# A change to a kernel

A Trainium2 kernel in Tile for eight cores. Each change is traced through the code before it is run; then its result is given, and at the end why.

## The inputs

From the reference program:

~~~python
kernel_name = 'mk_sandwich_d1_jaxref_r4_ddfb4d'
~~~

The reference program's inputs, by name, type and shape, before any split over the cores:

~~~text
L0_attn_hidden_states: bfloat16 [16, 512, 256]
L0_attn_ln_gamma: bfloat16 [256]
L0_attn_ln_beta: bfloat16 [256]
L0_attn_W_qkv: bfloat16 [768, 256]
L0_attn_b_qkv: bfloat16 [768]
L0_attn_W_out: bfloat16 [256, 256]
L0_attn_b_out: bfloat16 [256]
L0_ffn_router_kernel_DE: bfloat16 [256, 8]
L0_ffn_kernel_gating_EDF: bfloat16 [8, 256, 512]
L0_ffn_kernel_up_EDF: bfloat16 [8, 256, 512]
L0_ffn_kernel_down_EFD: bfloat16 [8, 512, 256]
~~~

## The kernel

This version passes the check below. Parts that the changes do not touch are left out, as marked.

~~~python
from contextlib import ExitStack
import concourse.bass as bass
from concourse import mybir
from concourse.masks import make_identity, make_upper_triangular
F = mybir.ActivationFunctionType
A = mybir.AluOpType
BF = mybir.dt.bfloat16
F32 = mybir.dt.float32
I32 = mybir.dt.int32
X = mybir.AxisListType.X
ET = mybir.EngineType
PSUM = bass.MemoryType.PSUM
CAP = 128
SLOTS = 8 * CAP
EPS = 1e-5
WARM = 10
QKV = 12
SAFE = 310.0
def input_shard_spec():
    return {"L0_attn_hidden_states": (("core_a", "core_b", "hbm"), None, None)}
def rsqrt(nc, pool, v, n, name):
    y = pool.tile([128, n], F32, name=name + "_y")
    t = pool.tile([128, n], F32, name=name + "_t")
    nc.vector.tensor_scalar(y[:].bitcast(I32), v.bitcast(I32), -0.5, float(0x5F3759DF), A.mult, A.add)
    for _ in range(2):
        nc.vector.tensor_tensor(t[:], y[:], y[:], A.mult)
        nc.vector.scalar_tensor_tensor(t[:], t[:], -0.5, v, A.mult, A.mult)
        nc.vector.scalar_tensor_tensor(y[:], t[:], 1.5, y[:], A.add, A.mult)
    return y
U = "step of a chain on one engine"
def wait(n, brief=()):
    for _ in range(n):
        yield
        if brief and brief[0]:
            return
def weave(streams):
    left = [[iter(s), n, 0] for s, n in streams]
    while left:
        one = min(left, key=lambda z: (z[2] + 1) / z[1])
        try:
            next(one[0])
            one[2] += 1
        except StopIteration:
            left.remove(one)
def kernel(tc, ins, outs):
    nc = tc.nc
    x_in = ins["L0_attn_hidden_states"]
    out = outs[0]
    with ExitStack() as es:
        cst = es.enter_context(tc.tile_pool(name="cst", bufs=1))
        wk = es.enter_context(tc.tile_pool(name="wk", bufs=2))
        pp = es.enter_context(tc.tile_pool(name="pp", bufs=1, space=PSUM))
        def ps(tag, bufs, shape, dt=F32):
            return pp.tile(shape, dt, tag=tag, bufs=bufs, name=tag)
        def rot(shape, dt=F32):
            n = 1
            for k in shape[1:]:
                n *= k
            w = 1024 if dt == F32 else 2048
            whole = ps("s", 3, [128, w], dt)
            t = whole[:, 0:n]
            if len(shape) == 3:
                t = t.rearrange("p (a b) -> p a b", a=shape[1])
            elif len(shape) == 4:
                t = t.rearrange("p (a b c) -> p a b c", a=shape[1], b=shape[2])
            return t
        sbig = rot
        ctp = lambda shape, dt=F32: ps("ct", 1, shape, dt)
        yp = lambda shape, dt=F32: ps("y", 1, shape, dt)
        start = ExitStack()
        start.enter_context(tc.manual_schedule(engines={ET.PE, ET.Activation, ET.DVE}))
        x = cst.tile([128, 8, 256], BF, name="x")
        xf = x_in.rearrange("b s h -> (b s) h").rearrange("(i p j) h -> p i j h", p=128, j=2)
        wq = cst.tile([128, 6, 256], BF, name="wq")
# ... lines 75 to 78 left out
        idb = cst.tile([128, 128], BF, name="idb")
        make_identity(nc, idb[:])
        io = cst.tile([128, 1], I32, name="io")
        nc.gpsimd.iota(io[:], pattern=[[0, 1]], base=0, channel_multiplier=1)
        idf = cst.tile([128, 128], F32, name="idf")
        make_identity(nc, idf[:])
        ones = cst.tile([1, 128], BF, name="ones")
        nc.gpsimd.memset(ones[:], 1.0)
        gb = cst.tile([128, 2, 2], BF, name="gb")
        bqp = cst.tile([128, 8], BF, name="bqp")
        bv = cst.tile([128, 2], BF, name="bv")
        rt = cst.tile([128, 2, 8], BF, name="rt")
        bo = cst.tile([1, 256], BF, name="bo")
        nc.vector.memset(bqp[:], 0.0)
        bqv = ins["L0_attn_b_qkv"]
        with nc.allow_non_contiguous_dma(reason="small vectors"):
            nc.scalar.dma_start(out=gb[:, 0, :], in_=ins["L0_attn_ln_gamma"].rearrange("(c p) -> p c", p=128))
            nc.scalar.dma_start(out=gb[:, 1, :], in_=ins["L0_attn_ln_beta"].rearrange("(c p) -> p c", p=128))
            for g in range(4):
# ... lines 98 to 100 left out
                )
            nc.gpsimd.dma_start(out=bv[:], in_=bqv[512:768].rearrange("(c p) -> p c", p=128))
            nc.gpsimd.dma_start(out=rt[:], in_=ins["L0_ffn_router_kernel_DE"].rearrange("(c p) e -> p c e", p=128))
        nc.gpsimd.dma_start(out=bo[:], in_=ins["L0_attn_b_out"][None, :])
        wo = cst.tile([128, 2, 256], BF, name="wo")
        nc.sync.dma_start(out=wo[:], in_=ins["L0_attn_W_out"].rearrange("(t p) h -> p t h", p=128))
        wg = cst.tile([128, 8, 2, 512], BF, name="wg")
        wu = cst.tile([128, 8, 2, 512], BF, name="wu")
        wd = cst.tile([128, 8, 4, 256], BF, name="wd")
# ... lines 110 to 113 left out
        io2 = cst.tile([128, 1], I32, name="io2")
        nc.vector.tensor_single_scalar(io2[:], io[:], 31, A.bitwise_and)
        bko = cst.tile([128, 1], F32, name="bko")
        nc.vector.tensor_scalar(bko[:], io2[:], 16.0, None, A.is_equal)
        grp = cst.tile([128, 1], I32, name="grp")
        nc.vector.tensor_single_scalar(grp[:], io[:], 5, A.arith_shift_right)
        low = cst.tile([128, 1], F32, name="low")
        nc.vector.tensor_scalar(low[:], io2[:], 16.0, None, A.is_lt)
        sel = cst.tile([128, 32], BF, name="sel")
# ... lines 123 to 125 left out
        zero = cst.tile([128, 256], BF, name="zero")
        nc.gpsimd.memset(zero[:], 0.0)
        upper = cst.tile([128, 128], BF, name="upper")
        make_upper_triangular(nc, upper[:], 1.0, diag=False)
        onesq = cst.tile([128, 128], BF, name="onesq")
        nc.gpsimd.memset(onesq[:], 1.0)
        iot8 = cst.tile([128, 8], F32, name="iot8")
        nc.gpsimd.iota(iot8[:], pattern=[[1, 8]], base=0, channel_multiplier=0, allow_small_or_imprecise_dtypes=True)
        iotm = cst.tile([128, 128], BF, name="iotm")
        nc.gpsimd.iota(iotm[:], pattern=[[1, 128]], base=-256, channel_multiplier=0, allow_small_or_imprecise_dtypes=True)
        ebase = cst.tile([128, 2, 8], BF, name="ebase")
        for q in range(2):
            nc.gpsimd.tensor_scalar_mul(ebase[:, q, :], iot8[:], CAP / 128)
        inb = cst.tile([128, 4], F32, name="inb")
        for g in range(4):
            nc.vector.tensor_scalar(inb[:, g : g + 1], grp[:], float(g), None, A.is_equal)
        gbf = cst.tile([128, 2, 2], F32, name="gbf")
        nc.gpsimd.tensor_copy(gbf[:], gb[:])
        bqf = cst.tile([128, 8], F32, name="bqf")
        nc.gpsimd.tensor_copy(bqf[:], bqp[:])
        rtf = cst.tile([128, 2, 8], F32, name="rtf")
        nc.gpsimd.tensor_copy(rtf[:], rt[:])
        nc.gpsimd.tensor_scalar(bqf[:, 4:8], bqf[:, 4:8], bko[:, 0:1], None, A.add)
        wT = cst.tile([128, 2, 8, 4, 32], BF, name="wT")
        nc.vector.memset(wT[:, :, :, :, 16:32], 0.0)
        wvT = cst.tile([128, 2, 256], BF, name="wvT")
        woT = cst.tile([128, 2, 256], BF, name="woT")
        QM = [cst.tile([128, 4, 4, 512], BF, name=f"QM{b}") for b in range(2)]
        KT = cst.tile([128, 4, 1024], BF, name="KT")
        va = cst.tile([128, 8, 16, 32], BF, name="va")
        nc.gpsimd.memset(va[:, :, :, 17:32], 0.0)
        nc.gpsimd.memset(va[:, :, :, 16:17], 1.0)
        for c in range(2):
            p = sbig([128, 6, 128], BF)
# ... lines 160 to 166 left out
            nc.scalar.activation(wvT[:, c, :].rearrange("p (o s) -> p o s", o=2), p[:, 4:6, :], F.Copy)
        warm = ctp([128, 512])
        for _ in range(WARM):
            nc.tensor.matmul(warm[:], wT[:, 0, 0].rearrange("p g s -> p (g s)"), wT[:, 0, 0:4].rearrange("p t g s -> p (t g s)"), start=True, stop=True)
        st = cst.tile([128, 8, 6], F32, name="st")
        mv = cst.tile([128, 8, 2], F32, name="mv")
        xn = cst.tile([128, 8, 256], BF, name="xn")
        xa = cst.tile([128, 8, 256], F32, name="xa")
        xnT = cst.tile([128, 2, 1024], BF, name="xnT")
        btot = cst.tile([128, 256], F32, name="btot")
        flags = cst.tile([1, 8], I32, name="flags")
        qk2 = cst.tile([1, 2], F32, name="qk2")
        xs = [nc.dram_tensor(f"xs{i}", [SLOTS, 256], BF).ap() for i in range(4)]
        yd = [nc.dram_tensor(f"yd{i}", [SLOTS, 256], BF).ap() for i in range(3)]
# ... lines 181 to 184 left out
        nrs = cst.tile([128, 8], F32, name="nrs")
        def ln1(b):
            t0 = 4 * b
            for t in range(t0, t0 + 4):
                nc.vector.bn_stats(st[:, t, :], x[:, t, :])
            for t in range(t0, t0 + 4):
                nc.vector.bn_aggr(mv[:, t, :], st[:, t, :])
            ve = cst.tile([128, 4], F32, name=f"ve{b}")
            nc.vector.tensor_scalar(ve[:], mv[:, t0 : t0 + 4, 1], 1.0 + EPS, EPS * EPS, A.mult, A.add)
            r12 = rsqrt(nc, cst, ve[:], 4, f"r12{b}")
            for i in range(4):
                t = t0 + i
                nc.vector.tensor_scalar(xn[:, t, :], x[:, t, :], mv[:, t, 0:1], r12[:, i : i + 1], A.subtract, A.mult)
        def xa_of(b):
            v1 = cst.tile([128, 4], F32, name=f"v1{b}")
            nc.vector.tensor_scalar_add(v1[:], mv[:, 4 * b : 4 * b + 4, 1], EPS)
            r1 = rsqrt(nc, cst, v1[:], 4, f"r1{b}")
            for i in range(4):
                t = 4 * b + i
                nc.gpsimd.tensor_scalar(xa[:, t, :], x[:, t, :], mv[:, t, 0:1], r1[:, i : i + 1], A.subtract, A.mult)
                nc.gpsimd.tensor_tensor(xa[:, t, :], xa[:, t, :], btot[:], A.add)
        def qkv(b):
            sl = slice(512 * b, 512 * b + 512)
# ... lines 208 to 215 left out
            mm = wk.tile([128, 2], F32, name="mm")
            late = []
            now_ = 512 if b else 256
            qs = wk.tile([128, 2, SLOTS], BF, name="xT", bufs=2)[:].rearrange("p c (t q) -> p (c t) q", t=2)
            for k in range(2):
                nqk = yp([128, 512])
                for t in range(4):
                    p = rot([128, 512])
# ... lines 224 to 229 left out
                    sq = wk.tile([128, 512], BF, name=("sq", "qt")[t % 2])
                    bias = bqf[:, 4 * k + t : 4 * k + t + 1]
                    if k == 0:
                        nc.scalar.activation(qs[:, t, :], p[:], F.Identity, bias=bias)
                        for g in range(4):
                            nc.vector.tensor_scalar_mul(QM[b][:, t, g, 0:now_], qs[:, t, 0:now_], inb[:, g : g + 1])
                        (nc.vector, nc.gpsimd)[b == 0].tensor_tensor(sq[:], qs[:, t, :], qs[:, t, :], A.mult)
                    else:
                        nc.vector.tensor_scalar_add(KT[:, t, sl], p[:], bias)
                        nc.scalar.activation(sq[:], p[:], F.Square, bias=bias)
                    def norm(t=t, k=k, sq=sq, nqk=nqk):
                        nc.tensor.matmul(nqk[32 * t : 32 * t + 32, :], sel[:], sq[:], start=True, stop=True, tile_position=(0, 32 * t))
                        if t == 3:
                            nc.vector.tensor_reduce(mm[:, k : k + 1], nqk[:], X, A.max)
                    late.append(norm)
                    yield
            for kp in range(2):
                p = rot([128, 2, 256])
                for j in range(2):
                    kt = 2 * kp + j
                    for c in range(2):
                        nc.tensor.matmul(
                            p[:, j, :], xnT[:, c, 512 * b + 128 * kt : 512 * b + 128 * kt + 128], wvT[:, c, :],
                            start=(c == 0), stop=(c == 1), skip_group_check=True,
                        )
                if late:
# ... lines 256 to 270 left out
        def guard(flag, parts):
            unsafe = nc.values_load(
                flags[0:1, flag : flag + 1], engines=[ET.PE, ET.DVE, ET.Activation, ET.Pool, ET.SP], min_val=0, max_val=1
            )
            with tc.If(unsafe > 0):
                nm = wk.tile([128, 4, 128], BF, name="nm", bufs=1)
                nc.vector.memset(nm[:], 0.0)
                for b, qa, qb in parts:
                    with tc.For_i(0, 4) as t, tc.For_i(qa, qb, 128) as q0:
                        kt = KT[:, bass.ds(t, 1), 512 * b : 512 * b + 512].rearrange("p a k -> p (a k)")
                        for h in range(2):
                            for g in range(2):
                                p = (ctp, yp)[g]([128, 512])
                                qm = QM[b][:, bass.ds(t, 1), 2 * h + g, bass.ds(q0, 128)].rearrange("p a q -> p (a q)")
                                nc.tensor.matmul(p[:], qm, kt, start=True, stop=True)
                                col = 32 * (2 * h + g) + 16
                                nc.vector.tensor_reduce(nm[:, 2 * h + g, col : col + 1], p[:], X, A.max, negate=True)
                        pt = ctp([128, 4, 128], BF)
                        for g in range(4):
                            nc.tensor.transpose(pt[:, g, :], nm[:, g, :], idb[:])
                        qm = QM[b][:, bass.ds(t, 1), :, bass.ds(q0, 128)].rearrange("p a g q -> p (a g) q")
                        nc.vector.tensor_tensor(qm, qm, pt[:], A.add)
# ... lines 293 to 296 left out
        def ptile():
            return wk.tile([128, 1024], BF, name="pt", bufs=6)
        def tiles(i):
            b, q0 = blocks[i]
            return slice(4 * b + q0 // 128, 4 * b + q0 // 128 + 2)
        def attn(i):
# ... lines 303 to 305 left out
            cts = wk.tile([128, 4, 256], BF, name="cts", bufs=1)[:, :, 0:nq]
            pend = []
            ct = None
            def av(t):
                for kc in range(4):
                    for g in range(4):
                        nc.tensor.matmul(
                            ct[32 * g : 32 * g + 32, t % 2, :],
                            va[:, 4 * b + kc, 4 * t + g, :],
                            pend[kc // kk][:, kc % kk, g, :],
                            start=(kc == 0 and t % 2 == 0),
                            stop=(kc == 3),
                            skip_group_check=True,
                            tile_position=(0, 32 * g),
                        )
# ... lines 321 to 323 left out
            for t in range(4):
                for kp in range(4 // kk):
                    s = sbig([128, kk, 4, nq])
                    for kc in range(kk):
                        k0 = 512 * b + 128 * (kp * kk + kc)
                        for h in range(4 // hh):
                            r = slice(hh * h, hh * h + hh)
                            nc.tensor.matmul(
                                s[:, kc, r, :], KT[:, t, k0 : k0 + 128], QM[b][:, t, r, q0 : q0 + nq], start=True, stop=True
                            )
                    pt = ptile()[:].rearrange("p (k g q) -> p k g q", k=kk, g=4)
                    nc.scalar.activation(pt, s, F.Exp, scale=0.25)
                    pend.append(pt)
                    if kp == (1 if kk == 1 else 0) and t > 0:
                        if t % 2 == 1:
                            ct = ctp([128, 2, nq])
                        av(t - 1)
                    yield
            av(3)
            st8[i] = cts
        def rsqrt_g(v, n, name):
            y = wk.tile([128, n], F32, name=name + "_y")
            t = wk.tile([128, n], F32, name=name + "_t")
# ... lines 347 to 356 left out
        def stats(src, nm, nt):
            m = wk.tile([128, 2, 2], F32, name=nm + "m")
            s6 = wk.tile([128, 2, 6], F32, name=nm + "s")
            for q in range(nt):
                nc.vector.bn_stats(s6[:, q, :], src[:, q, :])
            yield U
            for q in range(nt):
                nc.vector.bn_aggr(m[:, q, :], s6[:, q, :])
            v = wk.tile([128, nt], F32, name=nm + f"v{nt}")
            yield U
            nc.vector.tensor_scalar_add(v[:], m[:, 0:nt, 1], EPS)
            yield U
            r = yield from rsqrt_g(v[:], nt, nm + f"r{nt}")
            return m, r
        def post(i):
            nq, nt, tl = 256, 2, tiles(i)
            cts = st8.pop(i)
            ctx = wk.tile([128, 2, 16, 16], BF, name="ctx", bufs=1)[:, 0:nt]
# ... lines 375 to 380 left out
            rc = wk.tile([128, 2, 16], F32, name="rc", bufs=1)[:, 0:nt]
            nc.vector.reciprocal(rc, p[:, :, :, 16])
            yield U
            nc.vector.tensor_tensor(ctx, p[:, :, :, 0:16], rc.unsqueeze(3).to_broadcast([128, nt, 16, 16]), A.mult)
            yield from wait(2, past)
            p = rot([128, 2, nt, 128], BF)
            for c in range(2):
                for q in range(nt):
                    nc.tensor.transpose(p[:, c, q, :], ctx[:, q, 8 * c : 8 * c + 8, :].rearrange("p h d -> p (h d)"), idb[:])
            cT = wk.tile([128, 2, 2, 128], BF, name="cT", bufs=1)[:, :, 0:nt]
            nc.vector.tensor_copy(cT, p)
            yield from wait(2, past)
            po = rot([128, nt, 256])
            for q in range(nt):
                for c in range(2):
                    nc.tensor.matmul(po[:, q, :], cT[:, c, q, :], woT[:, c, :], start=(c == 0), stop=(c == 1), skip_group_check=True)
            tt_ = wk.tile([128, 2, 256], F32, name="tt_", bufs=1)[:, 0:nt]
            x1b = x1[:, tl, :]
            nc.vector.tensor_tensor(tt_, po, x1b, A.add)
            yield
            m, r = yield from stats(tt_, "la", nt)
            for q in range(nt):
                nc.vector.tensor_scalar(tt_[:, q, :], tt_[:, q, :], m[:, q, 0:1], r[:, q : q + 1], A.subtract, A.mult)
            yield U
            nc.vector.tensor_tensor(x1b, tt_, x[:, tl, :], A.add)
            yield U
            m, r = yield from stats(x1b, "lb", nt)
            xb = gr[i]["xb"][:]
            for q in range(nt):
                nc.gpsimd.tensor_scalar(xb[:, q, :], x1b[:, q, :], m[:, q, 0:1], r[:, q : q + 1], A.subtract, A.mult)
            yield from wait(5, past)
            p = rot([128, 2, nq])
            for q in range(nt):
                for c in range(2):
                    nc.tensor.transpose(p[:, c, 128 * q : 128 * q + 128], x1b[:, q, 128 * c : 128 * c + 128], idf[:])
            xTf = wk.tile([128, 2, 256], F32, name="xTf", bufs=1)[:, :, 0:nq]
            nc.vector.tensor_copy(xTf, p)
            yield from wait(2, past)
            pl = rot([128, nt, 8])
            for q in range(nt):
                for c in range(2):
                    nc.tensor.matmul(
                        pl[:, q, :], xTf[:, c, 128 * q : 128 * q + 128], rtf[:, c, :], start=(c == 0), stop=(c == 1), skip_group_check=True
                    )
            lg = wk.tile([128, 2, 8], F32, name="lg")[:, 0:nt]
            m8 = wk.tile([128, 2, 8], F32, name="m8")[:, 0:nt]
            mi = wk.tile([128, 2, 8], mybir.dt.uint32, name="mi")[:, 0:nt]
# ... lines 428 to 443 left out
            ng = wk.tile([128, 2, 9], F32, name="ng", bufs=1)[:, 0:nt]
            nc.vector.tensor_tensor(ng[:, :, 0:8], lg, m8[:, :, 0:1].to_broadcast([128, nt, 8]), A.subtract)
            nc.vector.tensor_tensor(ng[:, :, 8:9], m8[:, :, 1:2], m8[:, :, 0:1], A.subtract)
            ex = wk.tile([128, 2, 9], F32, name="ex", bufs=1)[:, 0:nt]
            sm = wk.tile([128, 2], F32, name="sm")[:, 0:nt]
# ... lines 449 to 453 left out
            rs = wk.tile([128, 2], F32, name="rs")[:, 0:nt]
            nc.vector.reciprocal(rs, sm)
            yield U
            dd = wk.tile([128, 2], F32, name="dd")[:, 0:nt]
            nc.vector.scalar_tensor_tensor(dd, ex[:, :, 8], 1.0, rs, A.subtract, A.mult)
            yield from wait(2, past)
            ed = wk.tile([128, 2], F32, name="ed")[:, 0:nt]
            nc.scalar.activation(ed, dd, F.Exp)
# ... lines 462 to 472 left out
        def spread(i, o12, w12):
            ow = wk.tile([128, 2, 2, 8], F32, name="ow", bufs=1)
            nc.vector.tensor_tensor(ow[:], o12, w12.unsqueeze(3).to_broadcast([128, 2, 2, 8]), A.mult)
            yield U
            wb = wk.tile([128, 2, 8], BF, name="wb", bufs=1)
            nc.vector.tensor_tensor(wb[:], ow[:, 0], ow[:, 1], A.add)
            yield from wait(2, past)
            gw = gr[i]["gw"]
            p = rot([128, 2, 8, 128], BF)
# ... lines 482 to 484 left out
            back = wk.tile([128, 2, 8, 128], BF, name="back", bufs=2)
# ... lines 486 to 488 left out
            for e in range(8):
                for q in range(2):
                    nc.tensor.matmul(
                        pw[:, e : e + 1], gw[:, q, e, :], wb[:, q, e : e + 1], start=(q == 0), stop=(q == 1), skip_group_check=True
                    )
            gr[i]["ws"] = ws = wk.tile([128, 8], F32, name="ws")
# ... lines 495 to 497 left out
        def route(i, o12):
            g = gr[i]
            sel8 = wk.tile([128, 2, 8], BF, name="sel8")
            nc.vector.tensor_tensor(sel8[:], o12[:, 0], o12[:, 1], A.add)
            yield U
            yield from wait(2, past)
            pc = rot([128, 3, 8])
            based = i < 3
            if based:
                nc.tensor.matmul(pc[:, 0:2, :], onesq[:], ebase[:], start=True, stop=False, skip_group_check=True)
            nc.tensor.matmul(pc[:, 0, :], upper[:], sel8[:, 0, :], start=not based, stop=True, skip_group_check=True)
            nc.tensor.matmul(pc[:, 1, :], onesq[:], sel8[:, 0, :], start=not based, stop=False, skip_group_check=True)
            nc.tensor.matmul(pc[:, 1, :], upper[:], sel8[:, 1, :], start=False, stop=True, skip_group_check=True)
            for q in range(2):
                nc.tensor.matmul(pc[0:1, 2, :], onesq[:, 0:1], sel8[:, q, :], start=(q == 0), stop=(q == 1), skip_group_check=True)
            if based:
                sl_ = wk.tile([128, 2, 2, 8], F32, name="sl_", bufs=1)
                nc.vector.tensor_tensor(sl_[:], o12, pc[:, 0:2, :].unsqueeze(1).to_broadcast([128, 2, 2, 8]), A.mult)
                yield U
            m1 = wk.tile([1, 1], F32, name="m1")
            nc.vector.tensor_reduce(m1[:], pc[0:1, 2, :], X, A.max)
            if based:
                with nc.allow_low_precision(reason="one nonzero whole number in each sum"):
                    nc.vector.tensor_reduce(g["idx"][:], sl_[:], X, A.add)
                yield U
            if i > 1:
                pos = wk.tile([128, 2, 8, 2], BF, name="pos", bufs=1)
                twice = lambda v: v.unsqueeze(3).to_broadcast([128, 2, 8, 2])
                counts = pc[:, 0:2, :]
                if based:
                    from0 = wk.tile([128, 2, 8], F32, name="from0", bufs=1)
                    nc.vector.scalar_tensor_tensor(
                        from0[:], iot8[:].unsqueeze(1).to_broadcast([128, 2, 8]), -float(CAP), counts, A.mult, A.add
                    )
                    yield U
                    counts = from0[:]
                nc.vector.scalar_tensor_tensor(pos[:], twice(sel8[:]), -256.0, twice(counts), A.mult, A.add)
                yield U
                g["gw"] = gw = wk.tile([128, 2, 8, 128], BF, name="gw", bufs=1)
                for q in range(2):
                    nc.vector.tensor_tensor(
                        gw[:, q].rearrange("p e (s k) -> p e s k", k=2),
                        iotm[:].rearrange("p (s k) -> p s k", k=2).unsqueeze(1).to_broadcast([128, 8, 64, 2]),
                        pos[:, q].unsqueeze(2).to_broadcast([128, 8, 64, 2]), A.is_equal,
                    )
                    yield U
            if not based:
                ready[i] = now[0]
            nc.vector.tensor_scalar(flags[:, 2 + i : 3 + i], m1[:], float(CAP), None, A.is_gt)
            if not based:
                return
            sc = []
            for q in range(2):
                for k in range(2):
                    one = nc.gpsimd.indirect_dma_start(
                        out=g["xs"],
                        out_offset=bass.IndirectOffsetOnAxis(ap=g["idx"][:, k, q : q + 1], axis=0),
                        in_=g["xb"][:, q, :],
                        in_offset=None,
                        bounds_check=SLOTS - 1,
                        oob_is_err=False,
                    )
                    for o in sc:
                        tc.declare_no_dep(one.ins, o, reason="scatters of one block write different rows")
                    sc.append(one.ins)
            g["xl"] = xl = wk.tile([128, 8, 256], BF, name="xl", bufs=2)
            nc.sync.dma_start(out=xl[:], in_=g["xs"].rearrange("(s p) d -> p s d", p=128))
            ready[i] = now[0]
        gr = []
        for i in range(4):
            gr.append(
                dict(
                    o12=cst.tile([128, 2, 2, 8], F32, name=f"o12{i}"),
                    idx=cst.tile([128, 2, 2], I32, name=f"idx{i}"),
                    w=cst.tile([128, 2, 2], F32, name=f"w{i}"),
                    xb=cst.tile([128, 2, 256], BF, name=f"xb{i}"),
                    xs=xs[i],
                    yd=yd[i] if i < 3 else None,
                )
            )
        def dense(ids):
            xT, wf, y = {}, {}, {}
            for i in ids:
                g = gr[i]
                xT[i] = ptile()[:, 0:512].rearrange("p (c q) -> p c q", c=2)
                p = ctp([128, 2, 256], BF)[:]
                for c in range(2):
                    for q in range(2):
                        nc.tensor.transpose(p[:, c, 128 * q : 128 * q + 128], g["xb"][:, q, 128 * c : 128 * c + 128], idb[:])
                nc.vector.tensor_copy(xT[i], p)
                wf[i] = wk.tile([128, 2, 2, 8], F32, name=f"wf{i % 2}", bufs=1)
# ... lines 589 to 594 left out
            with tc.For_i(0, 8) as e:
                for i in ids:
                    for f in range(4):
                        p = ctp([128, 2, 256])[:]
                        for k, w in enumerate((wg, wu)):
                            for c in range(2):
# ... lines 601 to 608 left out
                    for q in range(2):
                        p = ctp([128, 256])[:]
                        for f in range(4):
                            nc.tensor.matmul(
                                p, hh[:, f, 128 * q : 128 * q + 128],
                                wd[:, bass.ds(e, 1), f, :].rearrange("p a d -> p (a d)"), start=(f == 0), stop=(f == 3),
                            )
                        nc.vector.scalar_tensor_tensor(
                            y[i][:, q, :], p, wf[i][:, 0, q, bass.ds(e, 1)], y[i][:, q, :], A.mult, A.add
                        )
            for i in ids:
                run(out_ln(i, y[i], y[i], nc.vector))
        late = []
        count = [0]
        def due(n, f):
            late.append((count[0] + n, f))
        def flush(all_=False):
            while late and (all_ or late[0][0] <= count[0]):
                late.pop(0)[1]()
        def experts(gate_in, up_in, down):
            for e in range(8):
                pgu = rot([128, 2, 4, 128])
                for k, (w, src) in enumerate(((wg, gate_in(e)), (wu, up_in(e)))):
                    for f in range(4):
                        for c in range(2):
                            nc.tensor.matmul(
                                pgu[:, k, f, :], w[:, e, c, 128 * f : 128 * f + 128], src[:, c, :],
                                start=(c == 0), stop=(c == 1), skip_group_check=True,
                            )
                th = wk.tile([128, 4, 128], BF, name="th")
                nc.scalar.activation(th[:], pgu[:, 0], F.Tanh, scale=0.5)
                hh = wk.tile([128, 4, 128], BF, name="hh", bufs=4)
                up, cp = pgu[:, 1], None
                if past[0]:
                    ub = wk.tile([128, 4, 128], BF, name="ub")
                    cp = nc.scalar.copy(ub[:], up)
                    up = ub[:]
                a_ = wk.tile([128, 4, 128], BF, name="a_")
                one = nc.vector.scalar_tensor_tensor(a_[:], th[:], 1.0, pgu[:, 0], A.add, A.mult)
                if cp is not None:
                    tc.declare_no_dep(one.ins, cp.ins, reason="both only read the tile")
                tick()
                nc.vector.tensor_tensor(hh[:], a_[:], up, A.mult)
                flush()
                due(2, lambda e=e, hh=hh: down(e, hh))
                count[0] += 1
                unit()
                tick()
                yield
        def prep(i):
            gr[i]["xT"] = xT = wk.tile([128, 2, SLOTS], BF, name="xT", bufs=2)
            if i == 3:
                for c in range(2):
                    p = rot([128, SLOTS])
                    for h in range(2):
                        for q in range(2):
# ... lines 665 to 673 left out
            p = rot([128, 2, SLOTS], BF)
            for c in range(2):
                for j in range(8):
                    nc.tensor.transpose(p[:, c, 128 * j : 128 * j + 128], xl[:, j, 128 * c : 128 * c + 128], idb[:])
            for c in range(2):
                (nc.vector.tensor_copy, nc.scalar.copy)[c](xT[:, c, :], p[:, c, :])
        def ffn_sorted(i):
            g = gr[i]
            xT = g["xT"]
            keep = {}
            def down_back(e, hh):
                y = rot([128, 256]) if e == 7 else ctp([128, 256])
                for f in range(4):
                    nc.tensor.matmul(y[:], hh[:, f, :], wd[:, e, f, :], start=(f == 0), stop=(f == 3))
                while "back" not in g:
                    unit()
                    tick(4)
                ys = wk.tile([128, 512], BF, name=("sq", "qt")[e % 2])[:, 0:256]
                nc.scalar.activation(ys, y[:], F.Identity, scale=g["ws"][:, e : e + 1])
                due(1, lambda: back(e, ys))
            def back(e, ys):
                if e == 0:
                    keep["y"] = yp([128, 2, 256])
                for q in range(2):
                    nc.tensor.matmul(
                        keep["y"][:, q, :], g["back"][:, q, e, :], ys, start=(e == 0 and q == 0), stop=(e == 7), skip_group_check=True
                    )
                if e == 7:
                    y = keep["y"]
                    if i == 2:
                        y = wk.tile([128, 2, 256], F32, name="yv", bufs=1)
                        nc.scalar.copy(y[:], keep["y"][:])
                    st8[("y", i)] = y
                    gone[i] = now[0]
            def down(e, hh):
                if e % 2 == 0:
                    keep["y"] = (ctp if past[0] and e % 4 == 2 else yp)([128, 2, 256])
                y = keep["y"]
                for f in range(4):
                    nc.tensor.matmul(y[:, e % 2, :], hh[:, f, :], wd[:, e, f, :], start=(f == 0), stop=(f == 3), skip_group_check=True)
                if e % 2 == 1:
                    ys = wk.tile([128, 512], BF, name=("sq", "qt")[e // 2 % 2])[:].rearrange("p (j d) -> p j d", j=2)
                    nc.scalar.copy(ys, y[:])
                    nc.scalar.dma_start(out=g["yd"][128 * e - 128 : 128 * e + 128, :].rearrange("(j p) d -> p j d", j=2), in_=ys)
                if e == 7:
                    gather()
            def gather():
                yg = wk.tile([128, 2, 2, 256], BF, name="yg", bufs=1)
                for q in range(2):
                    for k in range(2):
                        nc.gpsimd.indirect_dma_start(
                            out=yg[:, q, k, :],
                            out_offset=None,
                            in_=g["yd"],
                            in_offset=bass.IndirectOffsetOnAxis(ap=g["idx"][:, k, q : q + 1], axis=0),
                            bounds_check=SLOTS - 1,
                            oob_is_err=False,
                        )
                st8[("y", i)] = yg
                gone[i] = now[0]
            xe = lambda e: xT[:, :, CAP * e : CAP * e + CAP]
            yield from experts(xe, xe, down_back if i > 1 else down)
        def combine(i):
            g, yg = gr[i], st8.pop(("y", i))
            y = wk.tile([128, 2, 256], F32, name="yv", bufs=1)
            for q in range(2):
                nc.vector.tensor_scalar_mul(y[:, q, :], yg[:, q, 0, :], g["w"][:, 0, q : q + 1])
            yield U
            for q in range(2):
                nc.vector.scalar_tensor_tensor(y[:, q, :], yg[:, q, 1, :], g["w"][:, 1, q : q + 1], y[:, q, :], A.mult, A.add)
                yield U
            yield from out_ln(i, y, y, nc.gpsimd)
        def overflow(ids, col):
            full = nc.values_load(flags[0:1, col : col + 1], engines=[ET.PE, ET.DVE, ET.Activation, ET.Pool, ET.SP], min_val=0, max_val=1)
            with tc.If(full > 0):
                dense(ids)
        def out_ln(i, y, t_, eng):
            tl = tiles(i)
            m, r = yield from stats(y, "lc", 2)
            for q in range(2):
                eng.tensor_scalar(t_[:, q, :], y[:, q, :], m[:, q, 0:1], r[:, q : q + 1], A.subtract, A.mult)
            for q in range(2):
                eng.tensor_tensor(res[:, tl.start + q, :], t_[:, q, :], x1[:, tl.start + q, :], A.add)
        def run(g):
            for _ in g:
                pass
        ln1(0)
        first = qkv(0)
        next(first)
        ln1(1)
        for _ in range(QKV - 1):
            next(first)
        guard(0, [(0, 0, 256)])
        run(first)
        start.close()
        def misc():
            for c in range(2):
# ... lines 771 to 780 left out
            for c in range(2):
                nc.tensor.matmul(pb[0:1, :], bv[:, c : c + 1], woT[:, c, :], start=(c == 0), stop=False)
            nc.tensor.matmul(pb[0:1, :], ones[0:1, 0:1], bo[:], start=False, stop=True)
            bt = cst.tile([1, 256], F32, name="bt")
            nc.vector.tensor_copy(bt[:], pb[0:1, :])
            bhi = cst.tile([1, 256], BF, name="bhi")
            nc.vector.tensor_copy(bhi[:], bt[:])
            blo = cst.tile([1, 256], BF, name="blo")
            nc.vector.tensor_tensor(blo[:], bt[:], bhi[:], A.subtract)
            pb2 = rot([128, 256])
            nc.tensor.matmul(pb2[:], ones[:], bhi[:], start=True, stop=False)
            nc.tensor.matmul(pb2[:], ones[:], blo[:], start=False, stop=True)
            nc.vector.tensor_copy(btot[:], pb2[:])
            xa_of(0)
            yield
            xa_of(1)
            yield from qkv(1)
        ev = [
            QM[i // 2][:].rearrange("p t g q -> p (t g q)")[:, 4096 * (i % 2) : 4096 * (i % 2) + 4096].rearrange("p (r n) -> p r n", r=8)
            for i in range(4)
        ]
        ov = out.rearrange("b s h -> (b s) h").rearrange("(r i p j) h -> i p r (j h)", p=128, i=4, j=2)
        incs = {}
        END = object()
        def step(g):
            while True:
                v = next(g, END)
                if v is END:
                    return False
                if v is not U:
                    return True
        beside = []
        now = [0.0]
        def advance(z):
            v = next(z[0], END)
            if v is END:
                beside.remove(z)
            else:
                z[1] = v is not U
        def unit():
            now[0] += 1.6
            if past[0]:
                for z in [z for z in beside if z[1]]:
                    z[1] = False
                    advance(z)
        def tick(n=2):
            if past[0]:
                for _ in range(n):
                    for z in [z for z in beside if not z[1]]:
                        advance(z)
        def posts(i):
            yield from post(i)
        def send(i):
            cc = col[0]
            mine = res[:, tiles(i), :].rearrange("p t h -> p (t h)")
            incs[i] = cc.remote_dma_broadcast_einops(ev[i], mine, remote_sem=cc.sems[i], repeat="R p f -> S p R f")
        def recv(i):
            cc = col[0]
            cc.wait_inc(cc.sems[i], incs[i], acquire=[ev[i]])
            nc.sync.dma_start(out=ov[i], in_=ev[i])
        def until(c):
            while not c():
                if past[0]:
                    unit()
                    tick(4)
                yield
        def close(i):
            while gone[i] is None or now[0] < gone[i] + (9 if i < 2 else 0):
                yield
            if i < 2:
                yield from combine(i)
            else:
                y = st8.pop(("y", i))
                yield U
                yield from out_ln(i, y, y, nc.gpsimd)
            yield from wait(3)
            overflow([i], 2 + i)
            send(i)
            yield from wait(4)
            recv(i)
        def prepare(i):
            if i < 4 and ready[i] is not None and now[0] >= ready[i] + (10 if i < 3 else 4) and "xT" not in gr[i]:
                prep(i)
        def filler():
            for i in range(4):
                yield from until(lambda: ready[i] is not None and (past[0] or now[0] >= ready[i] + 10))
                if "xT" not in gr[i]:
                    prep(i)
                    yield
                if i == 1:
                    yield from until(lambda: past[0])
                if i > 0:
                    beside.append([close(i - 1), True])
                for n, _ in enumerate(ffn_sorted(i)):
                    if n > 2:
                        prepare(i + 1)
                    yield
            flush(True)
            while beside:
                unit()
                tick(4)
            run(out_ln(3, st8[("y", 3)], wk.tile([128, 2, 256], F32, name="tt_", bufs=1), nc.vector))
            overflow([3], 5)
            send(3)
            recv(3)
        past, col = [False], []
        ready, gone = [None] * 4, [None] * 4
        with tc.manual_schedule(engines={ET.PE, ET.Activation, ET.Pool, ET.SP}):
            side, fill = [misc()], filler()
            for i in range(4):
                for n, _ in enumerate(attn(i)):
                    side = [g for g in side if step(g)]
                    now[0] += 1.2
                    if i >= 2 and n % 2:
                        step(fill)
                if i == 0:
                    while side:
                        side = [g for g in side if step(g)]
                    guard(1, [(0, 256, 512), (1, 0, 512)])
                side.append(posts(i))
            beside += [[g, False] for g in side]
            past[0] = True
            col.append(es.enter_context(tc.collective(replica_groups=[list(range(8))], shared_outs=[QM[0][:], QM[1][:]], sems=5)))
            with tc.manual_schedule(engines={ET.DVE}):
                while step(fill):
                    pass
~~~

## The check

Each version is built for the chip and then run in the instruction-level simulator with its race detector on. The run must end, and the outputs must be finite and agree with the reference within bounds. A version can fail by a data race, a semaphore race, a deadlock, NaN or inf, wrong values, a read of memory that it has not written, or a refusal by the build. The simulator fills memory that was never written with NaN and refuses most reads of bytes that still belong to an earlier tile. Tile gives a tile its slot at its first write; tiles of one tag take their slots in the order in which the code first writes them, while other ready work may be reordered; a deadlock over slots is found when the kernel is built.

## Change 1, to the kernel above

~~~diff
--- before.py
+++ after.py
@@ -28,10 +28,11 @@
         nc.vector.scalar_tensor_tensor(y[:], t[:], 1.5, y[:], A.add, A.mult)
     return y
 U = "step of a chain on one engine"
+L = "the next step is a long one"
 def wait(n, brief=()):
-    for _ in range(n):
+    for k in range(n):
         yield
-        if brief and brief[0]:
+        if k and brief and brief[0]:
             return
 def weave(streams):
     left = [[iter(s), n, 0] for s, n in streams]
@@ -401,9 +402,9 @@
             m, r = yield from stats(tt_, "la", nt)
             for q in range(nt):
                 nc.vector.tensor_scalar(tt_[:, q, :], tt_[:, q, :], m[:, q, 0:1], r[:, q : q + 1], A.subtract, A.mult)
-            yield U
+            yield L
             nc.vector.tensor_tensor(x1b, tt_, x[:, tl, :], A.add)
-            yield U
+            yield L
             m, r = yield from stats(x1b, "lb", nt)
             xb = gr[i]["xb"][:]
             for q in range(nt):
@@ -532,7 +533,7 @@
                     yield U
                     counts = from0[:]
                 nc.vector.scalar_tensor_tensor(pos[:], twice(sel8[:]), -256.0, twice(counts), A.mult, A.add)
-                yield U
+                yield L
                 g["gw"] = gw = wk.tile([128, 2, 8, 128], BF, name="gw", bufs=1)
                 for q in range(2):
                     nc.vector.tensor_tensor(
@@ -540,7 +541,7 @@
                         iotm[:].rearrange("p (s k) -> p s k", k=2).unsqueeze(1).to_broadcast([128, 8, 64, 2]),
                         pos[:, q].unsqueeze(2).to_broadcast([128, 8, 64, 2]), A.is_equal,
                     )
-                    yield U
+                    yield U if q else L
             if not based:
                 ready[i] = now[0]
             nc.vector.tensor_scalar(flags[:, 2 + i : 3 + i], m1[:], float(CAP), None, A.is_gt)
@@ -620,6 +621,7 @@
                 run(out_ln(i, y[i], y[i], nc.vector))
         late = []
         count = [0]
+        held = [False]
         def due(n, f):
             late.append((count[0] + n, f))
         def flush(all_=False):
@@ -647,7 +649,7 @@
                 one = nc.vector.scalar_tensor_tensor(a_[:], th[:], 1.0, pgu[:, 0], A.add, A.mult)
                 if cp is not None:
                     tc.declare_no_dep(one.ins, cp.ins, reason="both only read the tile")
-                tick()
+                tick(2, False)
                 nc.vector.tensor_tensor(hh[:], a_[:], up, A.mult)
                 flush()
                 due(2, lambda e=e, hh=hh: down(e, hh))
@@ -685,10 +687,12 @@
                 y = rot([128, 256]) if e == 7 else ctp([128, 256])
                 for f in range(4):
                     nc.tensor.matmul(y[:], hh[:, f, :], wd[:, e, f, :], start=(f == 0), stop=(f == 3))
+                held[0] = True
                 while "back" not in g:
                     unit()
                     tick(4)
                 ys = wk.tile([128, 512], BF, name=("sq", "qt")[e % 2])[:, 0:256]
+                held[0] = False
                 nc.scalar.activation(ys, y[:], F.Identity, scale=g["ws"][:, e : e + 1])
                 due(1, lambda: back(e, ys))
             def back(e, ys):
@@ -701,17 +705,19 @@
                 if e == 7:
                     y = keep["y"]
                     if i == 2:
-                        y = wk.tile([128, 2, 256], F32, name="yv", bufs=1)
+                        y = wk.tile([128, 2, 256], F32, name="tt_", bufs=1)
                         nc.scalar.copy(y[:], keep["y"][:])
                     st8[("y", i)] = y
                     gone[i] = now[0]
             def down(e, hh):
                 if e % 2 == 0:
-                    keep["y"] = (ctp if past[0] and e % 4 == 2 else yp)([128, 2, 256])
+                    held[0] = past[0] and e % 4 == 2
+                    keep["y"] = (ctp if held[0] else yp)([128, 2, 256])
                 y = keep["y"]
                 for f in range(4):
                     nc.tensor.matmul(y[:, e % 2, :], hh[:, f, :], wd[:, e, f, :], start=(f == 0), stop=(f == 3), skip_group_check=True)
                 if e % 2 == 1:
+                    held[0] = False
                     ys = wk.tile([128, 512], BF, name=("sq", "qt")[e // 2 % 2])[:].rearrange("p (j d) -> p j d", j=2)
                     nc.scalar.copy(ys, y[:])
                     nc.scalar.dma_start(out=g["yd"][128 * e - 128 : 128 * e + 128, :].rearrange("(j p) d -> p j d", j=2), in_=ys)
@@ -737,11 +743,12 @@
             g, yg = gr[i], st8.pop(("y", i))
             y = wk.tile([128, 2, 256], F32, name="yv", bufs=1)
             for q in range(2):
-                nc.vector.tensor_scalar_mul(y[:, q, :], yg[:, q, 0, :], g["w"][:, 0, q : q + 1])
-            yield U
+                nc.gpsimd.tensor_scalar_mul(y[:, q, :], yg[:, q, 0, :], g["w"][:, 0, q : q + 1])
+            yield
             for q in range(2):
+                yield L
                 nc.vector.scalar_tensor_tensor(y[:, q, :], yg[:, q, 1, :], g["w"][:, 1, q : q + 1], y[:, q, :], A.mult, A.add)
-                yield U
+            yield L
             yield from out_ln(i, y, y, nc.gpsimd)
         def overflow(ids, col):
             full = nc.values_load(flags[0:1, col : col + 1], engines=[ET.PE, ET.DVE, ET.Activation, ET.Pool, ET.SP], min_val=0, max_val=1)
@@ -807,7 +814,7 @@
                 v = next(g, END)
                 if v is END:
                     return False
-                if v is not U:
+                if v is not U and v is not L:
                     return True
         beside = []
         now = [0.0]
@@ -816,17 +823,17 @@
             if v is END:
                 beside.remove(z)
             else:
-                z[1] = v is not U
+                z[1], z[2] = v is not U and v is not L, v is L
         def unit():
             now[0] += 1.6
             if past[0]:
                 for z in [z for z in beside if z[1]]:
                     z[1] = False
                     advance(z)
-        def tick(n=2):
+        def tick(n=2, long=True):
             if past[0]:
                 for _ in range(n):
-                    for z in [z for z in beside if not z[1]]:
+                    for z in [z for z in beside if not z[1] and (long or not z[2])]:
                         advance(z)
         def posts(i):
             yield from post(i)
@@ -854,6 +861,8 @@
                 yield U
                 yield from out_ln(i, y, y, nc.gpsimd)
             yield from wait(3)
+            while held[0]:
+                yield
             overflow([i], 2 + i)
             send(i)
             yield from wait(4)
@@ -870,7 +879,7 @@
                 if i == 1:
                     yield from until(lambda: past[0])
                 if i > 0:
-                    beside.append([close(i - 1), True])
+                    beside.append([close(i - 1), True, False])
                 for n, _ in enumerate(ffn_sorted(i)):
                     if n > 2:
                         prepare(i + 1)
@@ -898,7 +907,7 @@
                         side = [g for g in side if step(g)]
                     guard(1, [(0, 256, 512), (1, 0, 512)])
                 side.append(posts(i))
-            beside += [[g, False] for g in side]
+            beside += [[g, False, False] for g in side]
             past[0] = True
             col.append(es.enter_context(tc.collective(replica_groups=[list(range(8))], shared_outs=[QM[0][:], QM[1][:]], sems=5)))
             with tc.manual_schedule(engines={ET.DVE}):
~~~

### Trace

1. Hunks in order.
- `L` is a new marker, and `wait` returns early only when `k` is nonzero.
- post: two `yield U` become `yield L` around the `x1b` add.
- route: `yield L` after `pos` and after the first `gw` half.
- `held = [False]` is new, and experts calls `tick(2, False)`.
- `down_back` sets `held[0]` around its loop over `"back" not in g`.
- `back`: the i == 2 copy goes to tag `tt_` (wk, bufs=1) instead of `yv`.
- `down`: `held[0]` is true while the `ct` PSUM slot is used (e = 2, 6), and cleared at odd e.
- combine: the two multiplies move to `nc.gpsimd`, with a plain `yield` and then `L` yields.
- step also tests for `L`; advance, tick and the `beside` entries carry a third field.
- close: `while held[0]: yield` before `overflow`.

2. Python state first. Is every `beside` entry three long? The entries are made at `beside.append([close(i - 1), True, False])` and `[[g, False, False] for g in side]`. `advance` writes `z[1], z[2]`, and `tick` reads both. `L` gives z[1] False and z[2] True. The short tick skips such an entry, while the later `tick()` of each expert and every `tick(4)` take it. `step` treats `L` like `U`. Nothing is left without a caller that advances it.

3. Can `while held[0]: yield` spin for ever? In `down_back`, held is True while `unit(); tick(4)` run until `"back"` is in g. That key has to come from spread(i), which posts(i) reaches (its setting line is left out). posts(i) is a different entry from close and does not test held, so the loop advances it. Then `held[0] = False` follows.

For `down`, an entry from `due(2, ...)` made at iteration e is flushed at e+2. So down(2) runs at iteration 4 (held True) and down(3) at iteration 5 (False). At the end of an ffn, iteration 7 has run down(5), so held is False while filler sits in `until`. down(6) and down(7) run at iterations 0 and 1 of the next ffn: True, then False. Before the final `while beside`, `flush(True)` has run everything down to the last `held[0] = False`. No spin remains.

4. What does held protect? `dense` allocates `ctp` tiles, and `ct` has one slot. At down(2) the slot is written, and it is read only after down(3) by `nc.scalar.copy(ys, y[:])`. An overflow traced between them would ask for the slot before its release. close yields None there, so only `unit()` advances it, and it sees held True at iteration 4. The overflow therefore moves to iteration 5 or later. In `down_back` held also covers the e == 7 case, where y is a `rot` tile; that only delays.

5. Tag `tt_`, one slot. Who holds it when `back` for i = 2 writes it? down_back(7) of ffn 2 runs in iteration 1 of ffn 3, and its `due(1, ...)` puts back(7) in iteration 2. ffn 3 starts only after `ready[3]` is set in route(3). That lies after the last printed use of post(3)'s `tt_`, `nc.vector.tensor_tensor(x1b, tt_, x[:, tl, :], A.add)`. So every reader of the old tile is traced before the ACT copy.

The next `tt_` is the one in `run(out_ln(3, ...))`, after `while beside` has emptied. By then close(2) has traced out_ln(2), the last reader. The shape is [128, 2, 256] F32 at all three places, so the slot does not grow. The `y` of `dense` lies in lines left out (589 to 594), so its tag is not known.

6. With i = 2 gone from `yv`, only combine(0) and combine(1) use it. Is the first tile released in time? gone[0] is set in iteration 1 of ffn 1, at some N. After k units now = N + 1.6k, and `gone[i] + 9` needs k = 6, which is the unit of iteration 6. The Pool multiplies are traced there. The unit of iteration 7 reaches the first `yield L`. The closing `tick()` of iteration 7 makes two advances, tracing both `scalar_tensor_tensor` halves.

out_ln(0) then takes about ten U steps (rsqrt_g is partly left out) at four ticks an iteration, so some three iterations. combine(1) starts six units after gone[1], which is set in iteration 1 of ffn 2. The Pool reads of the old `yv` are traced ahead of the new Pool write. In down_back's loop each unit still brings four ticks, so that order keeps.

7. `yg` has one slot and `gather(1)` refills it. It is traced in iteration 1 of ffn 2, when down(7) runs. The last reader in combine(0) was traced in iteration 7 of ffn 1 by step 6. The Pool queue therefore cannot hold the second gather ahead of a read it needs. combine(1) has no later gather.

8. Are the new Pool operands legal? `yg` is BF in SBUF, `y` is F32 in SBUF, and `g["w"]` is an F32 [128, 1] slice in SBUF. The Trainium skill's PSUM page bars GpSimd from PSUM, and none of these is in PSUM. `out_ln(2)` uses `nc.gpsimd` on y, and that y is still the SBUF copy made by `nc.scalar.copy(y[:], keep["y"][:])`.

Does the Pool multiply read landed bytes? The reads of `yg` follow DMA writes of the same tile and the DVE reads of `y` follow Pool writes, so Tile places both waits. The gather's inputs, `idx` and the ACT DMAs to `yd`, are traced earlier, so the Pool wait has no cycle.

9. Could later ticks keep a `rot` tile alive while PE passes through three more `s` slots? That would be a cycle: PE waits for a DVE read that follows work on PE's own result. The `L` points need checking.
- post: around the `x1b` add only `tt_`, `x1b` and `x` are live, and `po` was read before.
- route: `pc` is read by `m1`, `sl_`, `from0` or `pos`, all traced before the first `L`. The steps after it use `pos` and `iotm` in SBUF.
- combine: no PSUM tile.

The longer `wait` comes, in the printed lines, after the last read of a `rot` tile, such as `nc.vector.tensor_copy(cT, p)`, and before the next `rot`. No slot is carried over it. Lines 375 to 380, 482 to 484, 486 to 488 and 495 to 497 are left out.

10. gw has bufs=1, so route(3)'s write needs spread(2)'s matmuls traced before it. posts(2) is appended before attn(3) and is stepped at each of attn(3)'s yields with past False, when `wait` gives n yields in both versions. posts(3) starts only after attn(3). posts(2) stays a whole attn ahead, and the longer `wait` slows both alike.

11. Values: the fp32 multiply by `w` on Pool is the same arithmetic as before. The later `send` sits behind the same `overflow`, and `recv` still waits through `wait_inc`.

12. Weighing: no fault was found in the printed lines. The riskiest new access is the ACT write of the `tt_` tile for i = 2. It is closed by the wait on `ready[3]` ahead of ffn 3, and by `while beside` ahead of the final `tt_`. The residual doubt is a slot cycle through left-out lines of dense or post. The forecast is that the version should pass.

Verdict before the run: it passes the check (chance of passing: 86 in 100).

### Result

The version passed the check.

## Why change 1 passed

A near version deadlocked:

~~~text
concourse.bass_interp.DeadlockException: Deadlock detected!
Tile ct_3070 (needed by I-3068, BassTileConditionalBlock from kernel.py::750) is waiting for a slot of tag 'ct' (without tag= or offset=, a tile's tag is its name) of pool 'pp' (bufs=1); all of that tag's slots are held by ct_3040.
If the tiles on a line above must be live at the same time, raise bufs= for their tag or give some of them another tag.
Core 0, ins I-3160, InstRemoteDMABroadcastHostgenTriggerAnt from kernel.py::838 deadlocked waiting for instruction I-3158, InstTensorTensor from kernel.py::758 to complete in instruction I-3160
[cut]
~~~

From that version to this one:

~~~diff
--- before.py
+++ after.py
@@ -622,4 +622,5 @@
         late = []
         count = [0]
+        held = [False]
         def due(n, f):
             late.append((count[0] + n, f))
@@ -687,8 +688,10 @@
                 for f in range(4):
                     nc.tensor.matmul(y[:], hh[:, f, :], wd[:, e, f, :], start=(f == 0), stop=(f == 3))
+                held[0] = True
                 while "back" not in g:
                     unit()
                     tick(4)
                 ys = wk.tile([128, 512], BF, name=("sq", "qt")[e % 2])[:, 0:256]
+                held[0] = False
                 nc.scalar.activation(ys, y[:], F.Identity, scale=g["ws"][:, e : e + 1])
                 due(1, lambda: back(e, ys))
@@ -709,9 +712,11 @@
             def down(e, hh):
                 if e % 2 == 0:
-                    keep["y"] = (ctp if past[0] and e % 4 == 2 else yp)([128, 2, 256])
+                    held[0] = past[0] and e % 4 == 2
+                    keep["y"] = (ctp if held[0] else yp)([128, 2, 256])
                 y = keep["y"]
                 for f in range(4):
                     nc.tensor.matmul(y[:, e % 2, :], hh[:, f, :], wd[:, e, f, :], start=(f == 0), stop=(f == 3), skip_group_check=True)
                 if e % 2 == 1:
+                    held[0] = False
                     ys = wk.tile([128, 512], BF, name=("sq", "qt")[e // 2 % 2])[:].rearrange("p (j d) -> p j d", j=2)
                     nc.scalar.copy(ys, y[:])
@@ -857,4 +862,6 @@
                 yield from out_ln(i, y, y, nc.gpsimd)
             yield from wait(3)
+            while held[0]:
+                yield
             overflow([i], 2 + i)
             send(i)
~~~

The weakest place is tag `ct`, which has one slot. `down_back` puts `y` there for e below 7. It may then run `unit()` and `tick(4)` until `"back"` is in `g`, and only afterwards traces the `nc.scalar.activation` that reads `y`. Once `past[0]` is true, `down` leaves the same kind of gap between e = 2 or 6 and the `nc.scalar.copy(ys, y[:])` of the next odd e.

If `close` traces `overflow` inside such a gap, the conditional block needs a `ct` tile for `dense`. The reader that would free the slot comes later in the code, behind the block. Block and reader then wait on each other.

That is the near version's message: `ct_3070`, needed by a `BassTileConditionalBlock`, waits for `ct_3040`. The broadcast stuck behind I-3158 is likely a consequence. The message does not say which gap held `ct_3040`. It can be the wait for `"back"`; after e = 2 of ffn 1, `close(0)` is still waiting for `gone[0] + 9`, and after e = 6 it is still in `out_ln(0)`.

The lines that differ set `held[0]` over both gaps, and `while held[0]: yield` keeps `overflow` out. Those yields are plain, so `close` is retried at each `unit()`, while posts, which do not test `held`, go on to produce `"back"`. The rule comes from the message and the code: in a `tc.manual_schedule` region that orders the reader's engine, a block that needs a tag's one slot must not be traced before the read that frees it.

On a chip. No chip run of this version is shown, and a pass in the simulator leaves that open.

The trace in hindsight. The forecast was right. Steps 3 and 4 decided it: `held` keeps `dense` off the occupied `ct` slot and does not spin.

Step 4 is false in "sees held True at iteration 4" and in the move to iteration 5 that it draws from this. In ffn 1, `close(0)` is still waiting for `gone[0] + 9` there: four units give 6.4, and step 6 itself starts `combine(0)` at iteration 6. Step 4 names only e == 7 for `down_back` and never traces the `ctp` tile of e below 7.

Steps 3, 5, 6, 9 and 10 lean on left-out lines of spread, post, dense and rsqrt_g. The pass settles the doubt about a slot cycle.

To carry over. When generators are interleaved while tracing, list each span in which a one-slot PSUM tile is written but its reader is not yet traced, and check that no conditional block needing that tag can be traced inside it.
